# A change to a kernel

A Trainium2 kernel in raw Bass for eight cores. Each change is traced through the code before it is run; then its result is given, and at the end why.

## The inputs

From the reference program:

~~~python
kernel_name = 'mk_seq_preln_d1_jaxref_2048_1afed4'
def setup_inputs(seed: int = 0):
    np.random.seed(seed)
    _w = jnp.asarray
    def _L0_attn_setup():
        import jax, jax.numpy as jnp
        import numpy as np
        HEADS = 16
        key = jax.random.key(seed)
        ks = jax.random.split(key, 5)
        B, T, D = (2, 2048, 2048)
        s = 0.02
        return {'x': jax.random.normal(ks[0], (B, T, D), dtype=jnp.float32), 'Wq': jax.random.normal(ks[1], (D, D), dtype=jnp.float32) * s, 'Wk': jax.random.normal(ks[2], (D, D), dtype=jnp.float32) * s, 'Wv': jax.random.normal(ks[3], (D, D), dtype=jnp.float32) * s, 'Wo': jax.random.normal(ks[4], (D, D), dtype=jnp.float32) * s}
    _L0_attn_in = _L0_attn_setup()
    def _L0_ffn_setup():
        import jax, jax.numpy as jnp
        import numpy as np
        NORM_EPS = 1e-05
        def _quant_input(x):
            s = 127.0 / jnp.clip(jnp.max(jnp.abs(x), axis=-1, keepdims=True), 1e-05, None)
            return jnp.clip(jnp.round(x * s), -128.0, 127.0) / s
        def _rmsnorm(x, w, eps):
            return x * jax.lax.rsqrt(jnp.mean(x * x, axis=-1, keepdims=True) + eps) * w
        key = jax.random.key(seed)
        k0, k1, k2 = jax.random.split(key, 3)
        dim, hidden = (2048, 5632)
        x = jax.random.normal(k0, (4, 2048, dim), dtype=jnp.float32)
        w13 = jax.random.normal(k1, (2 * hidden, dim), dtype=jnp.float32) * 0.02
        w2 = jax.random.normal(k2, (dim, hidden), dtype=jnp.float32) * 0.02
        norm_w = jnp.ones((hidden,), dtype=jnp.float32)
        return {'x': x, 'w13': w13, 'w2': w2, 'norm_w': norm_w}
    _L0_ffn_in = _L0_ffn_setup()
    _d = {
        "L0_attn_x": _L0_attn_in["x"],
        "L0_attn_Wq": _L0_attn_in["Wq"],
        "L0_attn_Wk": _L0_attn_in["Wk"],
        "L0_attn_Wv": _L0_attn_in["Wv"],
        "L0_attn_Wo": _L0_attn_in["Wo"],
        "L0_ffn_w13": _L0_ffn_in["w13"],
        "L0_ffn_w2": _L0_ffn_in["w2"],
        "L0_ffn_norm_w": _L0_ffn_in["norm_w"],
    }
    _x0 = _d["L0_attn_x"]
    _d["L0_attn_x"] = jax.random.normal(jax.random.fold_in(jax.random.key(seed), 1), (4, 2048, 2048), dtype=_x0.dtype)
    del _x0
    return _d
~~~

## The kernel

This version passes the check below. Parts that the changes do not touch are left out, as marked.

~~~python
import contextlib
import numpy as np
import concourse.bass as bass
import concourse.mybir as mybir
from concourse.alu_op_type import AluOpType
from concourse.bass_utils import run_bass_kernel_spmd
F32 = mybir.dt.float32
BF16 = mybir.dt.bfloat16
AF = mybir.ActivationFunctionType
AX = mybir.AxisListType
ADD = AluOpType.add
SUB = AluOpType.subtract
MUL = AluOpType.mult
MAXOP = AluOpType.max
EPS = 1e-5
MAGIC = 12582912.0
RSCALE = 1.0 / 32.0
T, D, H, F = 2048, 2048, 16, 5632
TQ = T // 2
NB = T // 128
NQB = TQ // 128
DC = D // 128
FB = F // 128
NP = FB // 11
ISC = 1.0 / float(np.sqrt(T))
KIB = 1024
BASE = 16512
STEPS = []
# ... lines 29 to 32 left out
NS = len(STEPS)
FIRST = [k for k in range(NS) if STEPS[k][1] == STEPS[k][0] * 128]
PRE = []
for _b in range(NB):
    PRE.append([("V", 0, _b)])
    if _b % 4 == 3:
        PRE[_b].append(("K", 0, _b // 4))
        if _b // 4 < 2:
            PRE[_b].append(("Q", 0, _b // 4))
MAIN = []
for _h in range(H):
    m = []
    if _h < H - 1:
        m += [("K", _h + 1, 0), ("K", _h + 1, 2), ("Q", _h + 1, 0),
              ("Q", _h + 1, 1), ("K", _h + 1, 1), ("K", _h + 1, 3)]
        if _h % 4 == 0:
            m.insert(1, ("S", _h // 4, 0))
        g = _h // 4
        if g < 3 and _h % 4 < 3:
            lo, hi = ((0, 6), (6, 11), (11, 16))[_h % 4]
            m += [("V", g + 1, b) for b in range(lo, hi)]
    else:
        m += [("O", 0, 0), ("O", 1, 0)]
    MAIN.append(m)
UNITS = {"V": 16, "K": 16, "Q": 16, "S": 14, "O": 15}
TILES = [x for seg in PRE for x in seg] + [x for m in MAIN for x in m]
INDEX = {x: n for n, x in enumerate(TILES)}
def last_index(kind, a):
    return max(n for x, n in INDEX.items() if x[0] == kind and x[1] == a)
def fill_counts(h):
    total = sum(UNITS[x[0]] for x in MAIN[h])
    return [(k + 1) * total // NS - k * total // NS for k in range(NS)]
def tiles_done(h, k):
    upto = sum(fill_counts(h)[:k + 1])
    before = upto - fill_counts(h)[k]
    out, at = [], 0
    for x in MAIN[h]:
        at += UNITS[x[0]]
        if before < at <= upto:
            out.append(x)
    return out
FT = [(0, 0), (1, 0), (0, 1), (1, 1)]
# ... lines 75 to 77 left out
NT = len(FT)
LAST_OF_HALF = [max(t for t in range(NT) if FT[t][1] == hf) for hf in range(2)]
LAST_OF_FB = [max(t for t in range(NT) if FT[t][0] == fb) for fb in range(FB)]
def build_program():
    nc = bass.Bass("TRN2", target_bir_lowering=False)
    xt_d = nc.dram_tensor("xt", [T, D], F32, kind="ExternalInput").ap()
    wqk_d = nc.dram_tensor("wqk", [H, 128, 2 * D], F32, kind="ExternalInput").ap()
    wv_d = nc.dram_tensor("wv", [4, 128, DC * 512], F32, kind="ExternalInput").ap()
    wo_d = nc.dram_tensor("wo", [4, 128, DC * 512], F32, kind="ExternalInput").ap()
    w13_d = nc.dram_tensor("w13", [FB, 128, 2 * D], F32, kind="ExternalInput").ap()
    w2_d = nc.dram_tensor("w2", [4, 128, FB * 512], F32, kind="ExternalInput").ap()
    nw_d = nc.dram_tensor("nw", [128, FB], F32, kind="ExternalInput").ap()
    id_d = nc.dram_tensor("ident", [128, 128], F32, kind="ExternalInput").ap()
    mask_d = nc.dram_tensor("masks", [128, 256], F32, kind="ExternalInput").ap()
    out_d = nc.dram_tensor("out", [TQ, D], F32, kind="ExternalOutput").ap()
    x1sp_d = nc.dram_tensor("x1sp", [TQ, D], F32, kind="ExternalOutput").ap()
    def place(name, offset, cols, dtype):
        return nc.alloc_sbuf_tensor_at(name, [128, cols], dtype, offset=BASE + offset)
# ... lines 96 to 98 left out
    onesb = place("onesb", 1792, 128, BF16)
# ... lines 100 to 127 left out
    att = place("att", 68 * KIB, H * TQ, BF16)
    vt = [place("vt0", 100 * KIB, NB * 512, BF16), place("vt1", 132 * KIB, NB * 512, BF16)]
    wv = place("wv_sb", 116 * KIB, DC * 512, BF16)
    wqk = [place(f"wqk{i}", (148 + 8 * i) * KIB, 2 * D, BF16) for i in range(2)]
    qf = [place(f"qf{i}", (164 + 2 * i) * KIB, TQ, BF16) for i in range(2)]
    kf = [place(f"kf{i}", (168 + 4 * i) * KIB, T, BF16) for i in range(2)]
    pvu = [place(f"pvu{i}", (176 + 2 * i) * KIB, 512, F32) for i in range(2)]
    zs = [place(f"zs{i}", (180 + 2 * i) * KIB, 512, F32) for i in range(2)]
    rz = [place(f"rz{i}", (184 + 2 * i) * KIB, 512, F32) for i in range(2)]
    eb = [place(f"eb{i}", (188 + 2 * i) * KIB, 1024, BF16) for i in range(3)]
    xin = [place(f"xin{i}", (68 + 8 * i) * KIB, D, F32) for i in range(3)]
    xhat = [place(f"xhat{i}", (92 + 4 * i) * KIB, D, BF16) for i in range(2)]
    wo = [place("wo0", 100 * KIB, DC * 512, BF16), place("wo1", 116 * KIB, DC * 512, BF16),
          place("wo2", 36 * KIB, DC * 512, BF16), place("wo3", 52 * KIB, DC * 512, BF16)]
# ... lines 142 to 160 left out
    PS = es.enter_context(nc.psum_tensor("PS", [128, 4096], F32))
    PSb = PS[:].bitcast(BF16)
    sem = lambda name: es.enter_context(nc.semaphore(name))
    def bank(b, w=512):
        return PS[:, b * 512: b * 512 + w]
# ... lines 166 to 171 left out
    d_wqk = [sem(f"d_wqk{i}") for i in range(2)]
    d_wo = [sem(f"d_wo{i}") for i in range(4)]
# ... lines 174 to 176 left out
    d_w2 = [sem(f"d_w2{i}") for i in range(8)]
    d_x1r = [sem(f"d_x1r{i}") for i in range(8)]
    d_out = [sem(f"d_out{i}") for i in range(8)]
    g_acc = sem("g_acc")
    a_sd = sem("a_sd")
    a_xh = sem("a_xh")
    a_pj = sem("a_pj")
    a_exp = sem("a_exp")
# ... lines 185 to 192 left out
    v_rs = sem("v_rs")
    v_ev = sem("v_ev")
    v_mask = sem("v_mask")
    v_pvu = sem("v_pvu")
    v_att = sem("v_att")
    v_wo = sem("v_wo")
    v_st2 = sem("v_st2")
# ... lines 200 to 212 left out
    p_pj = sem("p_pj")
    p_s = sem("p_s")
    p_pv = sem("p_pv")
    p_wo = sem("p_wo")
# ... lines 217 to 222 left out
    NPASS = 4
    AHEAD, FIRST_RUN, LAST_RUN = 10, 4, 11
    def out_tile(idx):
        p, b = divmod(idx, 8)
        return 2 * (p // 2) + b // 4, (p % 2) * 4 + b % 4
    def pass_order(p):
        if p == 0:
            order = [(f, b) for f in range(AHEAD) for b in range(4)]
            order += [(f, b) for f in range(AHEAD) for b in (4, 5)]
            order += [(f, b) for f in range(AHEAD) for b in (6, 7)]
        else:
            order = [(f, b) for b in range(8) for f in range(FIRST_RUN)]
        order += [(f, b) for f in range(AHEAD if p == 0 else FIRST_RUN, FB - LAST_RUN)
                  for b in range(8)]
        return order + [(f, b) for b in range(8) for f in range(FB - LAST_RUN, FB)]
    blk = es.enter_context(nc.Block())
    @blk.sync
    def sync_program(sy):
# ... lines 241 to 243 left out
        for b in range(1, NB):
            if b >= 3:
                sy.wait_ge(a_xh, b - 2)
            if b == 4:
                sy.dma_start(identf[:], id_d[:]).then_inc(d_const, 16)
                sy.dma_start(masks[:], mask_d[:]).then_inc(d_const, 16)
                sy.dma_start(nw[:], nw_d[:]).then_inc(d_const, 16)
            sy.dma_start(xin[b % 3][:], xt_d[b * 128:(b + 1) * 128, :]).then_inc(d_x[b % 3], 16)
        sy.wait_ge(p_pj, max(last_index("K", H - 1), last_index("Q", H - 1)) + 1)
        for tc in range(2):
            sy.dma_start(x1s[tc][:], xt_d[tc * 128:(tc + 1) * 128, :]).then_inc(d_xr[tc], 16)
        sy.wait_ge(p_s, H * NS)
        sy.dma_start(x1s[2][:], xt_d[256:384, :]).then_inc(d_xr[2], 16)
        for tc in range(NQB):
            sy.wait_ge(v_wo, 4 * tc + 4)
# ... lines 259 to 284 left out
    def gpsimd_program(g):
        g.dma_start(identb[:], id_d[:]).then_inc(d_constb, 16)
        for q in range(4):
            g.dma_start(wv[:, q * 2048:(q + 1) * 2048],
                        wv_d[0][:, q * 2048:(q + 1) * 2048]).then_inc(d_wv0[q], 16)
        g.dma_start(wqk[0][:], wqk_d[0]).then_inc(d_wqk[0], 16)
        g.wait_ge(p_pj, 8)
        g.dma_start(wqk[1][:], wqk_d[1]).then_inc(d_wqk[1], 16)
        g.wait_ge(p_pj, last_index("V", 0) + 1)
        g.dma_start(wv[:], wv_d[1]).then_inc(d_wv, 16)
        for h in range(2, H):
            g.wait_ge(p_pj, max(last_index("K", h - 2), last_index("Q", h - 2)) + 1)
            g.dma_start(wqk[h % 2][:], wqk_d[h]).then_inc(d_wqk[h % 2], 16)
            if h in (4, 8):
                g.wait_ge(p_pj, last_index("V", h // 4) + 1)
                g.dma_start(wv[:], wv_d[h // 4 + 1]).then_inc(d_wv, 16)
            if h == 12:
                g.wait_ge(p_pj, last_index("V", 3) + 1)
                g.dma_start(wo[1][:], wo_d[1]).then_inc(d_wo[1], 16)
            if h == 13:
                g.wait_ge(p_pv, 12 * NS)
                g.dma_start(wo[0][:], wo_d[0]).then_inc(d_wo[0], 16)
        g.wait_ge(p_pj, max(last_index("K", H - 1), last_index("Q", H - 1)) + 1)
        g.dma_start(wo[2][:], wo_d[2]).then_inc(d_wo[2], 16)
        g.dma_start(wo[3][:], wo_d[3]).then_inc(d_wo[3], 16)
        g.wait_ge(p_pv, H * NS)
        g.dma_start(slab[0][:], w13_d[0]).then_inc(d_w13[0], 16)
        g.wait_ge(v_att, 2 * H)
        g.dma_start(slab[1][:], w13_d[1]).then_inc(d_w13[1], 16)
        g.wait_ge(p_t2, 2 * NQB)
        g.dma_start(slab[2][:], w13_d[2]).then_inc(d_w13[2], 16)
        g.dma_start(slab[3][:], w13_d[3]).then_inc(d_w13[3], 16)
        def load_w2(q, el, k):
            g.dma_start(w2s[4 * el + k][:], w2_d[2 * q + el][:, k * 5632:(k + 1) * 5632]
                        ).then_inc(d_w2[4 * el + k], 16)
# ... lines 320 to 355 left out
    def tensor_program(t):
        def project(n):
            kind, a, b = TILES[n]
            pb = n % 2
            if n >= 2:
                t.wait_ge(a_pj, n - 1)
            if kind == "V":
                if a > 0:
                    t.wait_ge(d_wv, 16 * a)
                else:
                    t.wait_ge(v_ev, 2 * b + 2)
                for c in range(DC):
                    if a == 0 and c % 4 == 0:
                        t.wait_ge(d_wv0[c // 4], 16)
                    ins = t.matmul(bank(pb), lnx[:, c * T + b * 128:c * T + b * 128 + 128],
                                   wv[:, c * 512:c * 512 + 512], start=(c == 0), stop=(c == DC - 1))
                    if c == DC - 1:
                        ins.then_inc(p_pj, 1)
                    yield
            elif kind in ("K", "Q"):
                t.wait_ge(d_wqk[a % 2], 16 * (a // 2 + 1))
                if a == 0:
                    t.wait_ge(v_ev, 8 * b + 8)
                w0 = D if kind == "K" else 0
                for c in range(DC):
                    ins = t.matmul(bank(pb), wqk[a % 2][:, w0 + c * 128:w0 + c * 128 + 128],
                                   lnx[:, c * T + b * 512:c * T + b * 512 + 512],
                                   start=(c == 0), stop=(c == DC - 1))
                    if c == DC - 1:
                        ins.then_inc(p_pj, 1)
                    yield
            elif kind == "S":
                t.wait_ge(a_pj, last_index("V", a) + 1)
                k = 0
                for hh in range(4):
                    for i in range(1, NQB):
                        for blkno in (i, NQB + i):
                            ins = t.matmul(PS[:, pb * 512 + hh * 8:pb * 512 + hh * 8 + 8],
                                           vt[a % 2][:, blkno * 512 + hh * 128:blkno * 512 + hh * 128 + 128],
                                           ind[:, i * 8:i * 8 + 8],
                                           start=(k == 0), stop=(k == 55), skip_group_check=True)
                            k += 1
                            if k == 56:
                                ins.then_inc(p_pj, 1)
                            if k % 4 == 0:
                                yield
            else:
                t.wait_ge(d_wo[a], 16)
                t.wait_ge(v_att, 2 * (H - 2) + 1)
                for c in range(DC - 1):
                    t.matmul(bank(pb), att[:, c * TQ:c * TQ + 128],
                             wo[a][:, c * 512:c * 512 + 512], start=(c == 0), stop=False)
                    yield
        def transposes1(b):
            t.wait_ge(a_xh, b + 1)
            if b >= 2:
                t.wait_ge(v_ev, 2 * b - 2)
            for half in range(2):
                bo = (4 + 2 * (b % 2) + half) * 1024
                for i in range(8):
                    c = half * 8 + i
                    ins = t.transpose(PSb[:, bo + i * 128:bo + i * 128 + 128],
                                      xhat[b % 2][:, c * 128:c * 128 + 128], identb[:])
                ins.then_inc(p_t, 1)
# ... lines 420 to 428 left out
                    pass
                n += 1
        def fill_stream(first):
            for m in range(first, len(TILES)):
                yield from project(m)
        stream = fill_stream(n)
        for h in range(H):
            hh, vb = h % 4, vt[(h // 4) % 2]
            for k, (i, lo, hi) in enumerate(STEPS):
                K = h * NS + k
                w = hi - lo
                half = lo // 512
                if k == 0:
                    t.wait_ge(a_pj, max(last_index("K", h), last_index("Q", h)) + 1)
                    if h % 4 == 0:
                        t.wait_ge(a_pj, last_index("V", h // 4) + 1)
                t.wait_ge(a_exp, K)
                t.matmul(bank(2, w), kf[h % 2][:, i * 128:i * 128 + 128],
                         qf[h % 2][:, lo:hi], start=True, stop=True)
                t.matmul(bank(3, w), kf[h % 2][:, TQ + i * 128:TQ + i * 128 + 128],
                         qf[h % 2][:, lo:hi], start=True, stop=True).then_inc(p_s, 1)
                for _ in range(fill_counts(h)[k]):
                    next(stream)
                t.wait_ge(a_exp, K + 1)
                if i == 0 and h >= 1:
                    t.wait_ge(v_pvu, 2 * h - 1 + half)
                o0 = lo - half * 512
                last = (i == (3 if half == 0 else 7))
                e = eb[K % 3]
                for x in range(2):
                    t.matmul(PS[:, (4 + half) * 512 + o0:(4 + half) * 512 + o0 + w],
                             vb[:, (x * NQB + i) * 512 + hh * 128:(x * NQB + i) * 512 + hh * 128 + 128],
                             e[:, x * 512:x * 512 + w], start=(i == 0 and x == 0), stop=(last and x == 1))
                for x in range(2):
                    ins = t.matmul(PS[:, (6 + half) * 512 + o0:(6 + half) * 512 + o0 + w],
                                   onesb[:], e[:, x * 512:x * 512 + w],
                                   start=(i == 0 and x == 0), stop=(last and x == 1))
                ins.then_inc(p_pv, 1)
        def transposes2(tc):
            t.wait_ge(v_xqr, tc + 1)
            if tc >= 2:
                t.wait_ge(v_xq, 2 * tc - 2)
            else:
                t.wait_ge(v_pvu, 2 * H)
            for half in range(2):
                bo = (4 + 2 * (tc % 2) + half) * 1024
                for i in range(8):
                    c = half * 8 + i
                    ins = t.transpose(PSb[:, bo + i * 128:bo + i * 128 + 128],
                                      xq[tc % 2][:, c * 128:c * 128 + 128], identb[:])
                ins.then_inc(p_t2, 1)
        for tc in range(NQB):
            for e in range(4):
                n = tc * 4 + e
                t.wait_ge(d_wo[e], 16)
                if n in (2, 3):
                    t.wait_ge(a_exp, H * NS)
                if n >= 4:
                    t.wait_ge(v_wo, n - 3)
                for c in range(DC - 1 if n < 2 else 0, DC):
                    if c == DC - 1:
                        t.wait_ge(v_att, 2 * H - 1 if tc < 4 else 2 * H)
                    elif c == 0:
                        t.wait_ge(v_att, 2 * H - 3 if tc < 4 else 2 * H - 2)
                    ins = t.matmul(bank(n % 4), att[:, c * TQ + tc * 128:c * TQ + tc * 128 + 128],
                                   wo[e][:, c * 512:c * 512 + 512], start=(c == 0), stop=(c == DC - 1))
                ins.then_inc(p_wo, 1)
            if 1 <= tc < NQB - 1:
                transposes2(tc - 1)
        def stats_transposes(hf, b0):
            t.wait_ge(v_mx, LAST_OF_HALF[hf] + 1)
            for j in range(4):
                t.transpose(PS[:, b0 * 512 + j * 128:b0 * 512 + j * 128 + 128],
                            mxacc[:, hf * 512 + j * 128:hf * 512 + j * 128 + 128], identf[:])
            t.wait_ge(g_acc, LAST_OF_HALF[hf] + 1)
            for j in range(4):
                ins = t.transpose(PS[:, (b0 + 1) * 512 + j * 128:(b0 + 1) * 512 + j * 128 + 128],
                                  sqacc[:, hf * 512 + j * 128:hf * 512 + j * 128 + 128], identf[:])
            ins.then_inc(p_st, 1)
        def broadcast(hf, b0):
            t.wait_ge(v_dg, hf + 1)
            t.matmul(bank(b0), onesf[:], dg[:], start=True, stop=True).then_inc(p_bc, 1)
# ... lines 511 to 571 left out
    def scalar_program(s):
        def evacuate(x):
            kind, a, b = x
            n = INDEX[x]
            pb = n % 2
            s.wait_ge(p_pj, n + 1)
            if kind == "V":
                s.activation(vt[a % 2][:, b * 512:b * 512 + 512], bank(pb), AF.Copy).then_inc(a_pj, 1)
            elif kind == "K":
                s.activation(kf[a % 2][:, b * 512:b * 512 + 512], bank(pb), AF.Copy).then_inc(a_pj, 1)
            elif kind == "Q":
                s.activation(qf[a % 2][:, b * 512:b * 512 + 512], bank(pb), AF.Copy).then_inc(a_pj, 1)
            else:
                if a >= 2:
                    s.wait_ge(v_pvu, 8 * (a - 1))
                s.activation(vsuf[a % 2][:], bank(pb, 32), AF.Copy).then_inc(a_pj, 1)
# ... lines 588 to 601 left out
        for h in range(H):
            for k, (i, lo, hi) in enumerate(STEPS):
                K = h * NS + k
                w = hi - lo
                s.wait_ge(p_s, K + 1)
                if k in FIRST:
                    s.wait_ge(v_mask, h * NQB + i + 1)
                if K >= 3:
                    s.wait_ge(p_pv, K - 2)
                src = PS[:, 1024:2048].rearrange("p (x w) -> p x w", x=2)[:, :, 0:w]
                dst = eb[K % 3][:].rearrange("p (x w) -> p x w", x=2)[:, :, 0:w]
                s.activation(dst, src, AF.Exp, scale=ISC).then_inc(a_exp, 1)
                if h < H - 1:
                    for x in tiles_done(h, k):
                        evacuate(x)
        for tc in range(NQB):
            s.wait_ge(v_st2, tc + 1)
# ... lines 619 to 626 left out
        def square(ti):
            fb, hf = FT[ti]
            s.wait_ge(v_g, ti + 1)
            if ti >= 2:
                s.wait_ge(g_acc, ti - 1)
                s.wait_ge(v_mx, ti - 1)
            s.activation(sq[ti % 2][:], arena[:, fb * TQ + hf * 512:fb * TQ + hf * 512 + 512],
                         AF.Square).then_inc(a_sq, 1)
# ... lines 635 to 650 left out
    def vector_program(v):
# ... lines 652 to 663 left out
        def evac_t1(b):
            for half in range(2):
                v.wait_ge(p_t, 2 * b + half + 1)
                bo = (4 + 2 * (b % 2) + half) * 1024
                v.tensor_copy(lnx3[:, half * 8:half * 8 + 8, b * 128:b * 128 + 128],
                              PSb[:, bo:bo + 1024].rearrange("p (c w) -> p c w", w=128)).then_inc(v_ev, 1)
        def moments(x, i, landed):
            for e in range(4):
                landed(e)
                v.bn_stats(bst[i][:, 6 * e:6 * e + 6], x[:, e * 512:e * 512 + 512])
            v.drain()
            return v.bn_aggr(mv[i], bst[i][:])
        def shift_scale(i):
            v.reciprocal(rstd[i], sd[i])
            v.drain()
            return v.scalar_tensor_tensor(nmr[i], mv[i][:, 0:1], -1.0, rstd[i], op0=MUL, op1=MUL)
# ... lines 680 to 691 left out
        evac_t1(NB - 1)
        v.wait_ge(d_const, 48)
        v.tensor_tensor(nw2[:], nw[:], nw[:], op=MUL)
        def head_sums(h, half):
            g = h // 4
            last = 6 if half == 0 else NS - 1
            v.wait_ge(p_pv, h * NS + last + 1)
            if h % 4 == 0:
                v.wait_ge(a_pj, INDEX[("S", g, 0)] + 1)
            suf = vsuf[g % 2][:, (h % 4) * 8 + half * 4:(h % 4) * 8 + half * 4 + 4]
            v.tensor_tensor(pvu[half][:].rearrange("p (j w) -> p j w", w=128),
                            bank(4 + half).rearrange("p (j w) -> p j w", w=128),
                            suf.unsqueeze(2).to_broadcast([128, 4, 128]), op=ADD)
            v.tensor_tensor(zs[half][:].rearrange("p (j w) -> p j w", w=128),
                            bank(6 + half).rearrange("p (j w) -> p j w", w=128),
                            cnt[:, half * 4:half * 4 + 4].unsqueeze(2).to_broadcast([128, 4, 128]),
                            op=ADD).then_inc(v_pvu, 1)
        def head_recip(half, piece):
            if piece == 0:
                v.drain()
            v.reciprocal(rz[half][:, piece * 256:piece * 256 + 256],
                         zs[half][:, piece * 256:piece * 256 + 256])
        def head_out(h, half):
            v.drain()
            v.tensor_tensor(att[:, h * TQ + half * 512:h * TQ + half * 512 + 512],
                            pvu[half][:], rz[half][:], op=MUL).then_inc(v_att, 1)
        mask3 = masks[:].rearrange("p (x w) -> p x w", x=2)
        for h in range(H):
            for k, (i, lo, hi) in enumerate(STEPS):
                if k not in FIRST:
                    continue
                v.wait_ge(p_s, h * NS + k + 1)
                s3 = PS[:, 1024:2048].rearrange("p (x w) -> p x w", x=2)[:, :, 0:128]
                v.tensor_tensor(s3, s3, mask3, op=MUL).then_inc(v_mask, 1)
                if i == 0 and h >= 1:
                    head_sums(h - 1, 1)
                elif i in (1, 2) and h >= 1:
                    head_recip(1, i - 1)
                elif i == 3 and h >= 1:
                    head_out(h - 1, 1)
                elif i == 4:
                    head_sums(h, 0)
                elif i in (5, 6):
                    head_recip(0, i - 5)
                elif i == 7:
                    head_out(h, 0)
        head_sums(H - 1, 1)
        head_recip(1, 0)
        head_recip(1, 1)
        head_out(H - 1, 1)
        def evac_t2(tc):
            xq3 = xqfm[:].rearrange("p (c w) -> p c w", w=TQ)
            for half in range(2):
                v.wait_ge(p_t2, 2 * tc + half + 1)
                bo = (4 + 2 * (tc % 2) + half) * 1024
                v.tensor_copy(xq3[:, half * 8:half * 8 + 8, tc * 128:tc * 128 + 128],
                              PSb[:, bo:bo + 1024].rearrange("p (c w) -> p c w", w=128)).then_inc(v_xq, 1)
        def row_scale(tc):
            v.wait_ge(a_y, tc + 1)
            v.reduce_max(mx1, yb[:], axis=AX.X, apply_absolute_value=True)
            v.drain()
            v.tensor_scalar(rs1[:, tc:tc + 1], mx1, EPS, 1.0 / 127.0, op0=MAXOP, op1=MUL)
            v.drain()
            v.reciprocal(s1[tc % 2], rs1[:, tc:tc + 1]).then_inc(v_s1, 1)
        def round_row(tc):
            v.wait_ge(a_z, tc + 1)
            if tc >= 2:
                v.wait_ge(p_t2, 2 * tc - 2)
            v.tensor_scalar(xq[tc % 2][:], yb[:], MAGIC, MAGIC, op0=ADD, op1=SUB).then_inc(v_xqr, 1)
        for tc in range(NQB):
            x1 = x1s[tc % 3]
            for e in range(4):
                n = tc * 4 + e
                v.wait_ge(p_wo, n + 1)
                v.wait_ge(d_xr[tc % 3], 16 * (tc // 3 + 1))
                v.tensor_tensor(x1[:, e * 512:e * 512 + 512], bank(n % 4),
                                x1[:, e * 512:e * 512 + 512], op=ADD).then_inc(v_wo, 1)
                if tc >= 1 and e == 0:
                    row_scale(tc - 1)
# ... lines 771 to 786 left out
        def gate(ti):
            fb, hf = FT[ti]
            g0 = arena[:, fb * TQ + hf * 512:fb * TQ + hf * 512 + 512]
            v.wait_ge(a_r, ti + 1)
            v.wait_ge(p_f, 2 * ti + 2)
            v.tensor_tensor(ut[ti % 2][:], bank(2 * (ti % 4) + 1), rt[ti % 2][:], op=MUL).then_inc(v_u, 1)
            if ti >= 1 and ti - 1 != LAST_OF_HALF[0]:
                peak(ti - 1)
            v.wait_ge(v_u, ti + 1)
            v.tensor_tensor(g0, ut[ti % 2][:], rt[ti % 2][:], op=MUL).then_inc(v_g, 1)
        def peak(ti):
            fb, hf = FT[ti]
            acc = mxacc[:, hf * 512:hf * 512 + 512]
            v.wait_ge(a_sq, ti + 1)
            if fb == 0:
                v.tensor_scalar(acc, sq[ti % 2][:], nw2[:, 0:1], None, op0=MUL).then_inc(v_mx, 1)
            else:
                v.wait_ge(v_mx, ti)
                v.scalar_tensor_tensor(acc, sq[ti % 2][:], nw2[:, fb:fb + 1], acc,
                                       op0=MUL, op1=MAXOP).then_inc(v_mx, 1)
# ... lines 807 to 833 left out
        def spread(hf, b0):
            v.wait_ge(p_bc, hf + 1)
            v.tensor_copy(sbc[:, hf * 512:hf * 512 + 512], bank(b0)).then_inc(v_bc, 1)
        nq = [0]
        def quantize(hf, f0, f1):
            for f in range(f0, f1 + 1):
                g0 = lambda x: arena[:, x * TQ + hf * 512:x * TQ + hf * 512 + 512]
                if f < f1:
                    v.scalar_tensor_tensor(zt[(hf * FB + f) % 3][:], g0(f), nw[:, f:f + 1],
                                           sbc[:, hf * 512:hf * 512 + 512], op0=MUL, op1=MUL)
                if f > f0:
                    v.drain()
                    v.tensor_scalar(g0(f - 1), zt[(hf * FB + f - 1) % 3][:], MAGIC, MAGIC,
                                    op0=ADD, op1=SUB).then_inc(v_q, 1)
                    nq[0] += 1
        def result(idx):
            tc = out_tile(idx)[1]
            v.wait_ge(p_o, idx + 1)
            v.wait_ge(d_x1r[idx % 8], 16 * (idx // 8 + 1))
            v.scalar_tensor_tensor(ot[idx % 8][:], bank(idx % 8), rs2[:, tc:tc + 1],
                                   ot[idx % 8][:], op0=MUL, op1=ADD).then_inc(v_o, 1)
# ... lines 855 to 883 left out
_PROG = []
def _get_prog():
    if not _PROG:
        _PROG.append(build_program())
    return _PROG[0]
def make_inputs(x, Wq, Wk, Wv, Wo, w13, w2, norm_w, n_cores=8):
    def rows_to_partitions(w, n):
        c = w.shape[0] // 128
        return np.ascontiguousarray(
            w.reshape(c, 128, w.shape[1] // n, n).transpose(2, 1, 0, 3)
        ).reshape(w.shape[1] // n, 128, c * n)
    wqk = np.ascontiguousarray(np.concatenate(
        [rows_to_partitions(Wq, 128), rows_to_partitions(Wk, 128)], axis=2))
    wv = rows_to_partitions(Wv, 512)
    wo = rows_to_partitions(Wo, 512)
# ... lines 899 to 935 left out
~~~

## The check

Each version is built for the chip and then run in the instruction-level simulator with its race detector on. The run must end, and the outputs must be finite and agree with the reference within bounds. A version can fail by a data race, a semaphore race, a deadlock, NaN or inf, wrong values, a read of memory that it has not written, or a refusal by the build. The simulator fills memory that was never written with NaN and refuses most reads of bytes that still belong to an earlier tile. The race detector takes semaphore waits and drains, with what follows from them, as order. Queue order serves between TensorE's matmuls and transposes, except in the row-tile case below; on another engine it does not order a compute instruction's write after an earlier compute instruction's read, whatever the distance. It also counts as data races, when nothing orders them, two engines on one PSUM bank and 32-partition quadrant, reads included; two matmuls from different row tiles of one tiling mode into one bank and quadrant; and two Pool instructions in which different Q7 cores both read or both write the same 16 partitions, the cores being counted from each operand's start partition. A wait on an engine's compute instruction covers its earlier compute instructions. Most reads of SBUF or PSUM bytes last written under another tensor's name are refused, padding included.

## Change 1, to the kernel above

~~~diff
--- before.py
+++ after.py
@@ -35,33 +35,54 @@
 PRE = []
 for _b in range(NB):
     PRE.append([("V", 0, _b)])
-    if _b % 4 == 3:
-        PRE[_b].append(("K", 0, _b // 4))
-        if _b // 4 < 2:
-            PRE[_b].append(("Q", 0, _b // 4))
+    PRE[_b] += {3: [("K", 0, 0), ("Q", 0, 0)], 7: [("Q", 0, 1)], 11: [("K", 0, 2)]}.get(_b, [])
+UNITS = {"V": 16, "K": 16, "Q": 16, "S": 14, "O": 15, "Z": 2}
+FILL = NS - 1
 MAIN = []
 for _h in range(H):
-    m = []
+    m = [("K", _h, 1), ("K", _h, 3)]
+    if _h % 4 == 0:
+        m.append(("S", _h // 4, 0))
     if _h < H - 1:
-        m += [("K", _h + 1, 0), ("K", _h + 1, 2), ("Q", _h + 1, 0),
-              ("Q", _h + 1, 1), ("K", _h + 1, 1), ("K", _h + 1, 3)]
-        if _h % 4 == 0:
-            m.insert(1, ("S", _h // 4, 0))
-        g = _h // 4
-        if g < 3 and _h % 4 < 3:
-            lo, hi = ((0, 6), (6, 11), (11, 16))[_h % 4]
-            m += [("V", g + 1, b) for b in range(lo, hi)]
+        m += [("K", _h + 1, 0), ("K", _h + 1, 2), ("Q", _h + 1, 0), ("Q", _h + 1, 1)]
+        if _h // 4 < 3:
+            m += [("V", _h // 4 + 1, b) for b in range(4 * (_h % 4), 4 * (_h % 4) + 4)]
     else:
-        m += [("O", 0, 0), ("O", 1, 0)]
+        m.append(("O", 0, 0))
+    total = sum(UNITS[x[0]] for x in m)
+    for step, z in ((8, ("Z", _h, 0)), (2, ("Z", _h - 1, 1))):
+        at = 0
+        while sum(UNITS[x[0]] for x in m[:at]) * FILL < step * total:
+            at += 1
+        if z[1] >= 0:
+            m.insert(at, z)
     MAIN.append(m)
-UNITS = {"V": 16, "K": 16, "Q": 16, "S": 14, "O": 15}
+MAIN[H - 1].append(("Z", H - 1, 1))
 TILES = [x for seg in PRE for x in seg] + [x for m in MAIN for x in m]
 INDEX = {x: n for n, x in enumerate(TILES)}
+CLEARED = {x: 1 + sum(y[0] not in "ZO" for y in TILES[:n]) for n, x in enumerate(TILES)}
+def z_count(x):
+    return 2 * x[1] + x[2] + 1
 def last_index(kind, a):
     return max(n for x, n in INDEX.items() if x[0] == kind and x[1] == a)
+def last_cleared(kind, a):
+    return CLEARED[TILES[last_index(kind, a)]]
+def proj_bank(n):
+    return 7 if n == len(TILES) - 1 else n % 2
+def wo_bank(n):
+    return (n % 4) ^ proj_bank(INDEX[("O", 0, 0)])
 def fill_counts(h):
-    total = sum(UNITS[x[0]] for x in MAIN[h])
-    return [(k + 1) * total // NS - k * total // NS for k in range(NS)]
+    total = sum(UNITS[x[0]] for x in MAIN[h] if x != ("Z", H - 1, 1))
+    if h < H - 1:
+        upto = [k * total // FILL for k in range(FILL + 1)]
+    else:
+        own = 2 * UNITS["K"] + UNITS["Z"]
+        upto = [k * own // 6 for k in range(6)] + [own + k * (total - own) // 5 for k in range(6)]
+    return [upto[k + 1] - upto[k] for k in range(FILL)] + [0]
+def acc_count(K, half):
+    h, k = divmod(K, NS)
+    per = [sum(STEPS[j][1] // 512 == half for j in range(n)) for n in (k, NS)]
+    return h * per[1] + per[0]
 def tiles_done(h, k):
     upto = sum(fill_counts(h)[:k + 1])
     before = upto - fill_counts(h)[k]
@@ -135,6 +156,9 @@
     zs = [place(f"zs{i}", (180 + 2 * i) * KIB, 512, F32) for i in range(2)]
     rz = [place(f"rz{i}", (184 + 2 * i) * KIB, 512, F32) for i in range(2)]
     eb = [place(f"eb{i}", (188 + 2 * i) * KIB, 1024, BF16) for i in range(3)]
+    csum = [place(f"csum{i}", (194 + 2 * i) * KIB, 512, F32) for i in range(2)]
+    zhi = [place(f"zhi{i}", (198 + 2 * i) * KIB, 512, BF16) for i in range(2)]
+    zlo = [place(f"zlo{i}", (199 + 2 * i) * KIB, 512, BF16) for i in range(2)]
     xin = [place(f"xin{i}", (68 + 8 * i) * KIB, D, F32) for i in range(3)]
     xhat = [place(f"xhat{i}", (92 + 4 * i) * KIB, D, BF16) for i in range(2)]
     wo = [place("wo0", 100 * KIB, DC * 512, BF16), place("wo1", 116 * KIB, DC * 512, BF16),
@@ -177,6 +201,9 @@
     d_w2 = [sem(f"d_w2{i}") for i in range(8)]
     d_x1r = [sem(f"d_x1r{i}") for i in range(8)]
     d_out = [sem(f"d_out{i}") for i in range(8)]
+    g_sum = sem("g_sum")
+    g_sumh = sem("g_sumh")
+    g_hl = sem("g_hl")
     g_acc = sem("g_acc")
     a_sd = sem("a_sd")
     a_xh = sem("a_xh")
@@ -193,6 +220,9 @@
     v_rs = sem("v_rs")
     v_ev = sem("v_ev")
     v_mask = sem("v_mask")
+    v_sum = sem("v_sum")
+    v_hl = sem("v_hl")
+    v_z = sem("v_z")
     v_pvu = sem("v_pvu")
     v_att = sem("v_att")
     v_wo = sem("v_wo")
@@ -249,7 +279,7 @@
                 sy.dma_start(masks[:], mask_d[:]).then_inc(d_const, 16)
                 sy.dma_start(nw[:], nw_d[:]).then_inc(d_const, 16)
             sy.dma_start(xin[b % 3][:], xt_d[b * 128:(b + 1) * 128, :]).then_inc(d_x[b % 3], 16)
-        sy.wait_ge(p_pj, max(last_index("K", H - 1), last_index("Q", H - 1)) + 1)
+        sy.wait_ge(p_pj, last_index("K", H - 1) + 1)
         for tc in range(2):
             sy.dma_start(x1s[tc][:], xt_d[tc * 128:(tc + 1) * 128, :]).then_inc(d_xr[tc], 16)
         sy.wait_ge(p_s, H * NS)
@@ -292,9 +322,22 @@
         g.dma_start(wqk[1][:], wqk_d[1]).then_inc(d_wqk[1], 16)
         g.wait_ge(p_pj, last_index("V", 0) + 1)
         g.dma_start(wv[:], wv_d[1]).then_inc(d_wv, 16)
-        for h in range(2, H):
-            g.wait_ge(p_pj, max(last_index("K", h - 2), last_index("Q", h - 2)) + 1)
-            g.dma_start(wqk[h % 2][:], wqk_d[h]).then_inc(d_wqk[h % 2], 16)
+        def column_sums(h, k):
+            i, lo, hi = STEPS[k]
+            K = h * NS + k
+            done = acc_count(K, 0)
+            e = eb[K % 3]
+            a = csum[0][:, lo:hi]
+            g.wait_ge(a_exp, K + 1)
+            if i == 0:
+                g.wait_ge(g_hl, h)
+                g.tensor_tensor(a, e[:, 0:hi - lo], e[:, 512:512 + hi - lo], op=ADD).then_inc(g_sum, 2)
+            else:
+                g.wait_ge(g_sum, 2 * done)
+                g.tensor_tensor(a, a, e[:, 0:hi - lo], op=ADD).then_inc(g_sum, 1)
+                g.wait_ge(g_sum, 2 * done + 1)
+                g.tensor_tensor(a, a, e[:, 512:512 + hi - lo], op=ADD).then_inc(g_sum, 1)
+        for h in range(H):
             if h in (4, 8):
                 g.wait_ge(p_pj, last_index("V", h // 4) + 1)
                 g.dma_start(wv[:], wv_d[h // 4 + 1]).then_inc(d_wv, 16)
@@ -304,10 +347,20 @@
             if h == 13:
                 g.wait_ge(p_pv, 12 * NS)
                 g.dma_start(wo[0][:], wo_d[0]).then_inc(d_wo[0], 16)
-        g.wait_ge(p_pj, max(last_index("K", H - 1), last_index("Q", H - 1)) + 1)
+            for k in (0, 2, 4, 6):
+                column_sums(h, k)
+            if h >= 1:
+                g.wait_ge(p_pj, INDEX[("Z", h - 1, 0)] + 1)
+            g.wait_ge(g_sum, 2 * acc_count(h * NS + NS, 0))
+            g.tensor_copy(zhi[0][:], csum[0][:]).then_inc(g_sumh, 1)
+            g.wait_ge(g_sumh, h + 1)
+            g.tensor_tensor(zlo[0][:], csum[0][:], zhi[0][:], op=SUB).then_inc(g_hl, 1)
+            g.wait_ge(p_pj, last_index("K", h) + 1)
+            if h + 2 < H:
+                g.dma_start(wqk[h % 2][:], wqk_d[h + 2]).then_inc(d_wqk[h % 2], 16)
         g.dma_start(wo[2][:], wo_d[2]).then_inc(d_wo[2], 16)
         g.dma_start(wo[3][:], wo_d[3]).then_inc(d_wo[3], 16)
-        g.wait_ge(p_pv, H * NS)
+        g.wait_ge(p_pj, INDEX[("Z", H - 1, 1)] + 1)
         g.dma_start(slab[0][:], w13_d[0]).then_inc(d_w13[0], 16)
         g.wait_ge(v_att, 2 * H)
         g.dma_start(slab[1][:], w13_d[1]).then_inc(d_w13[1], 16)
@@ -356,9 +409,13 @@
     def tensor_program(t):
         def project(n):
             kind, a, b = TILES[n]
-            pb = n % 2
+            pb = proj_bank(n)
             if n >= 2:
-                t.wait_ge(a_pj, n - 1)
+                x = TILES[n - 2]
+                if x[0] == "Z":
+                    t.wait_ge(v_z, z_count(x))
+                else:
+                    t.wait_ge(a_pj, CLEARED[x])
             if kind == "V":
                 if a > 0:
                     t.wait_ge(d_wv, 16 * a)
@@ -385,7 +442,7 @@
                         ins.then_inc(p_pj, 1)
                     yield
             elif kind == "S":
-                t.wait_ge(a_pj, last_index("V", a) + 1)
+                t.wait_ge(a_pj, last_cleared("V", a))
                 k = 0
                 for hh in range(4):
                     for i in range(1, NQB):
@@ -399,13 +456,26 @@
                                 ins.then_inc(p_pj, 1)
                             if k % 4 == 0:
                                 yield
+            elif kind == "Z":
+                sums(a, b, bank(pb))
+                yield
+                yield
             else:
                 t.wait_ge(d_wo[a], 16)
-                t.wait_ge(v_att, 2 * (H - 2) + 1)
+                t.wait_ge(v_att, 2 * (H - 2))
                 for c in range(DC - 1):
+                    if c == DC - 2:
+                        t.wait_ge(v_att, 2 * (H - 2) + 1)
                     t.matmul(bank(pb), att[:, c * TQ:c * TQ + 128],
                              wo[a][:, c * 512:c * 512 + 512], start=(c == 0), stop=False)
                     yield
+        def sums(h, half, out):
+            if half == 0:
+                t.wait_ge(g_hl, h + 1)
+            else:
+                t.wait_ge(v_hl, h + 1)
+            t.matmul(out, onesb[:], zhi[half][:], start=True, stop=False)
+            t.matmul(out, onesb[:], zlo[half][:], start=False, stop=True).then_inc(p_pj, 1)
         def transposes1(b):
             t.wait_ge(a_xh, b + 1)
             if b >= 2:
@@ -429,26 +499,39 @@
                     pass
                 n += 1
         def fill_stream(first):
-            for m in range(first, len(TILES)):
+            for m in range(first, len(TILES) - 1):
                 yield from project(m)
         stream = fill_stream(n)
+        def scores(h, k):
+            i, lo, hi = STEPS[k]
+            K = h * NS + k
+            w = hi - lo
+            if k == 0:
+                t.wait_ge(a_pj, max(CLEARED[("K", h, 0)], CLEARED[("K", h, 2)], CLEARED[("Q", h, 0)]))
+            elif k == 1:
+                t.wait_ge(a_pj, CLEARED[("Q", h, 1)])
+            elif k == FIRST[4]:
+                t.wait_ge(a_pj, last_cleared("K", h))
+            if K >= 2:
+                t.wait_ge(a_exp, K - 1)
+            b0 = 2 + 4 * (K % 2)
+            t.matmul(bank(b0, w), kf[h % 2][:, i * 128:i * 128 + 128],
+                     qf[h % 2][:, lo:hi], start=True, stop=True)
+            t.matmul(bank(b0 + 1, w), kf[h % 2][:, TQ + i * 128:TQ + i * 128 + 128],
+                     qf[h % 2][:, lo:hi], start=True, stop=True).then_inc(p_s, 1)
+        scores(0, 0)
         for h in range(H):
             hh, vb = h % 4, vt[(h // 4) % 2]
             for k, (i, lo, hi) in enumerate(STEPS):
                 K = h * NS + k
                 w = hi - lo
                 half = lo // 512
-                if k == 0:
-                    t.wait_ge(a_pj, max(last_index("K", h), last_index("Q", h)) + 1)
-                    if h % 4 == 0:
-                        t.wait_ge(a_pj, last_index("V", h // 4) + 1)
-                t.wait_ge(a_exp, K)
-                t.matmul(bank(2, w), kf[h % 2][:, i * 128:i * 128 + 128],
-                         qf[h % 2][:, lo:hi], start=True, stop=True)
-                t.matmul(bank(3, w), kf[h % 2][:, TQ + i * 128:TQ + i * 128 + 128],
-                         qf[h % 2][:, lo:hi], start=True, stop=True).then_inc(p_s, 1)
+                if K + 1 < H * NS:
+                    scores((K + 1) // NS, (K + 1) % NS)
                 for _ in range(fill_counts(h)[k]):
                     next(stream)
+                if k == 0 and h % 4 == 0:
+                    t.wait_ge(a_pj, last_cleared("V", h // 4))
                 t.wait_ge(a_exp, K + 1)
                 if i == 0 and h >= 1:
                     t.wait_ge(v_pvu, 2 * h - 1 + half)
@@ -456,13 +539,10 @@
                 last = (i == (3 if half == 0 else 7))
                 e = eb[K % 3]
                 for x in range(2):
-                    t.matmul(PS[:, (4 + half) * 512 + o0:(4 + half) * 512 + o0 + w],
-                             vb[:, (x * NQB + i) * 512 + hh * 128:(x * NQB + i) * 512 + hh * 128 + 128],
-                             e[:, x * 512:x * 512 + w], start=(i == 0 and x == 0), stop=(last and x == 1))
-                for x in range(2):
-                    ins = t.matmul(PS[:, (6 + half) * 512 + o0:(6 + half) * 512 + o0 + w],
-                                   onesb[:], e[:, x * 512:x * 512 + w],
-                                   start=(i == 0 and x == 0), stop=(last and x == 1))
+                    ins = t.matmul(PS[:, (4 + half) * 512 + o0:(4 + half) * 512 + o0 + w],
+                                   vb[:, (x * NQB + i) * 512 + hh * 128:(x * NQB + i) * 512 + hh * 128 + 128],
+                                   e[:, x * 512:x * 512 + w], start=(i == 0 and x == 0),
+                                   stop=(last and x == 1))
                 ins.then_inc(p_pv, 1)
         def transposes2(tc):
             t.wait_ge(v_xqr, tc + 1)
@@ -477,22 +557,28 @@
                     ins = t.transpose(PSb[:, bo + i * 128:bo + i * 128 + 128],
                                       xq[tc % 2][:, c * 128:c * 128 + 128], identb[:])
                 ins.then_inc(p_t2, 1)
+        def output(n, c0, c1):
+            tc, e = divmod(n, 4)
+            t.wait_ge(d_wo[e], 16)
+            if n >= 4 and c0 == 0:
+                t.wait_ge(v_wo, n - 3)
+            for c in range(c0, c1):
+                if c == DC - 1:
+                    t.wait_ge(v_att, 2 * H - 1 if tc < 4 else 2 * H)
+                elif c == 0:
+                    t.wait_ge(v_att, 2 * H - 3 if tc < 4 else 2 * H - 2)
+                ins = t.matmul(bank(wo_bank(n)), att[:, c * TQ + tc * 128:c * TQ + tc * 128 + 128],
+                               wo[e][:, c * 512:c * 512 + 512], start=(c == 0), stop=(c == DC - 1))
+            if c1 == DC:
+                ins.then_inc(p_wo, 1)
+        t.wait_ge(v_z, 2 * H - 1)
+        output(1, 0, DC - 1)
+        sums(H - 1, 1, bank(proj_bank(len(TILES) - 1)))
+        output(2, 0, DC - 1)
+        output(3, 0, DC - 1)
         for tc in range(NQB):
             for e in range(4):
-                n = tc * 4 + e
-                t.wait_ge(d_wo[e], 16)
-                if n in (2, 3):
-                    t.wait_ge(a_exp, H * NS)
-                if n >= 4:
-                    t.wait_ge(v_wo, n - 3)
-                for c in range(DC - 1 if n < 2 else 0, DC):
-                    if c == DC - 1:
-                        t.wait_ge(v_att, 2 * H - 1 if tc < 4 else 2 * H)
-                    elif c == 0:
-                        t.wait_ge(v_att, 2 * H - 3 if tc < 4 else 2 * H - 2)
-                    ins = t.matmul(bank(n % 4), att[:, c * TQ + tc * 128:c * TQ + tc * 128 + 128],
-                                   wo[e][:, c * 512:c * 512 + 512], start=(c == 0), stop=(c == DC - 1))
-                ins.then_inc(p_wo, 1)
+                output(4 * tc + e, DC - 1 if tc == 0 else 0, DC)
             if 1 <= tc < NQB - 1:
                 transposes2(tc - 1)
         def stats_transposes(hf, b0):
@@ -573,7 +659,7 @@
         def evacuate(x):
             kind, a, b = x
             n = INDEX[x]
-            pb = n % 2
+            pb = proj_bank(n)
             s.wait_ge(p_pj, n + 1)
             if kind == "V":
                 s.activation(vt[a % 2][:, b * 512:b * 512 + 512], bank(pb), AF.Copy).then_inc(a_pj, 1)
@@ -608,11 +694,14 @@
                     s.wait_ge(v_mask, h * NQB + i + 1)
                 if K >= 3:
                     s.wait_ge(p_pv, K - 2)
-                src = PS[:, 1024:2048].rearrange("p (x w) -> p x w", x=2)[:, :, 0:w]
+                    s.wait_ge(g_sum, 2 * acc_count(K - 2, 0))
+                    s.wait_ge(v_sum, acc_count(K - 2, 1))
+                b0 = 2 + 4 * (K % 2)
+                src = PS[:, b0 * 512:b0 * 512 + 1024].rearrange("p (x w) -> p x w", x=2)[:, :, 0:w]
                 dst = eb[K % 3][:].rearrange("p (x w) -> p x w", x=2)[:, :, 0:w]
                 s.activation(dst, src, AF.Exp, scale=ISC).then_inc(a_exp, 1)
-                if h < H - 1:
-                    for x in tiles_done(h, k):
+                for x in tiles_done(h, k):
+                    if x[0] not in "ZO":
                         evacuate(x)
         for tc in range(NQB):
             s.wait_ge(v_st2, tc + 1)
@@ -692,23 +781,44 @@
         evac_t1(NB - 1)
         v.wait_ge(d_const, 48)
         v.tensor_tensor(nw2[:], nw[:], nw[:], op=MUL)
-        def head_sums(h, half):
+        def column_sums(h, k):
+            i, lo, hi = STEPS[k]
+            K = h * NS + k
+            e = eb[K % 3]
+            a = csum[1][:, lo - 512:hi - 512]
+            v.wait_ge(a_exp, K + 1)
+            v.drain()
+            if i == 0:
+                v.tensor_tensor(a, e[:, 0:hi - lo], e[:, 512:512 + hi - lo], op=ADD).then_inc(v_sum, 1)
+            else:
+                v.tensor_tensor(a, a, e[:, 0:hi - lo], op=ADD)
+                v.drain()
+                v.tensor_tensor(a, a, e[:, 512:512 + hi - lo], op=ADD).then_inc(v_sum, 1)
+        def high_low(h):
+            if h >= 1:
+                v.wait_ge(p_pj, INDEX[("Z", h - 1, 1)] + 1)
+            v.drain()
+            v.tensor_copy(zhi[1][:], csum[1][:])
+            v.drain()
+            v.tensor_tensor(zlo[1][:], csum[1][:], zhi[1][:], op=SUB).then_inc(v_hl, 1)
+        def head_pv(h, half):
             g = h // 4
-            last = 6 if half == 0 else NS - 1
-            v.wait_ge(p_pv, h * NS + last + 1)
+            v.wait_ge(p_pv, h * NS + (7 if half == 0 else NS))
             if h % 4 == 0:
-                v.wait_ge(a_pj, INDEX[("S", g, 0)] + 1)
+                v.wait_ge(a_pj, CLEARED[("S", g, 0)])
             suf = vsuf[g % 2][:, (h % 4) * 8 + half * 4:(h % 4) * 8 + half * 4 + 4]
             v.tensor_tensor(pvu[half][:].rearrange("p (j w) -> p j w", w=128),
                             bank(4 + half).rearrange("p (j w) -> p j w", w=128),
-                            suf.unsqueeze(2).to_broadcast([128, 4, 128]), op=ADD)
+                            suf.unsqueeze(2).to_broadcast([128, 4, 128]), op=ADD).then_inc(v_pvu, 1)
+        def head_z(h, half):
+            n = INDEX[("Z", h, half)]
+            v.wait_ge(p_pj, n + 1)
             v.tensor_tensor(zs[half][:].rearrange("p (j w) -> p j w", w=128),
-                            bank(6 + half).rearrange("p (j w) -> p j w", w=128),
+                            bank(proj_bank(n)).rearrange("p (j w) -> p j w", w=128),
                             cnt[:, half * 4:half * 4 + 4].unsqueeze(2).to_broadcast([128, 4, 128]),
-                            op=ADD).then_inc(v_pvu, 1)
+                            op=ADD).then_inc(v_z, 1)
         def head_recip(half, piece):
-            if piece == 0:
-                v.drain()
+            v.drain()
             v.reciprocal(rz[half][:, piece * 256:piece * 256 + 256],
                          zs[half][:, piece * 256:piece * 256 + 256])
         def head_out(h, half):
@@ -716,26 +826,42 @@
             v.tensor_tensor(att[:, h * TQ + half * 512:h * TQ + half * 512 + 512],
                             pvu[half][:], rz[half][:], op=MUL).then_inc(v_att, 1)
         mask3 = masks[:].rearrange("p (x w) -> p x w", x=2)
+        def mask(K):
+            if K % NS not in FIRST:
+                return
+            v.wait_ge(p_s, K + 1)
+            b0 = 2 + 4 * (K % 2)
+            s3 = PS[:, b0 * 512:b0 * 512 + 1024].rearrange("p (x w) -> p x w", x=2)[:, :, 0:128]
+            v.tensor_tensor(s3, s3, mask3, op=MUL).then_inc(v_mask, 1)
+        mask(0)
         for h in range(H):
             for k, (i, lo, hi) in enumerate(STEPS):
-                if k not in FIRST:
-                    continue
-                v.wait_ge(p_s, h * NS + k + 1)
-                s3 = PS[:, 1024:2048].rearrange("p (x w) -> p x w", x=2)[:, :, 0:128]
-                v.tensor_tensor(s3, s3, mask3, op=MUL).then_inc(v_mask, 1)
-                if i == 0 and h >= 1:
-                    head_sums(h - 1, 1)
-                elif i in (1, 2) and h >= 1:
-                    head_recip(1, i - 1)
-                elif i == 3 and h >= 1:
+                if h * NS + k + 1 < H * NS:
+                    mask(h * NS + k + 1)
+                if lo >= 512:
+                    column_sums(h, k)
+                if k == 0 and h >= 1:
+                    head_pv(h - 1, 1)
+                elif k == 2 and h >= 1:
+                    head_recip(0, 1)
+                    head_out(h - 1, 0)
+                elif k == 4 and h >= 1:
+                    head_z(h - 1, 1)
+                    head_recip(1, 0)
+                elif k == 6 and h >= 1:
+                    head_recip(1, 1)
                     head_out(h - 1, 1)
-                elif i == 4:
-                    head_sums(h, 0)
-                elif i in (5, 6):
-                    head_recip(0, i - 5)
-                elif i == 7:
-                    head_out(h, 0)
-        head_sums(H - 1, 1)
+                elif k == 7:
+                    head_pv(h, 0)
+                elif k == 10:
+                    head_z(h, 0)
+                    head_recip(0, 0)
+                elif k == 11:
+                    high_low(h)
+        head_recip(0, 1)
+        head_out(H - 1, 0)
+        head_pv(H - 1, 1)
+        head_z(H - 1, 1)
         head_recip(1, 0)
         head_recip(1, 1)
         head_out(H - 1, 1)
@@ -764,7 +890,7 @@
                 n = tc * 4 + e
                 v.wait_ge(p_wo, n + 1)
                 v.wait_ge(d_xr[tc % 3], 16 * (tc // 3 + 1))
-                v.tensor_tensor(x1[:, e * 512:e * 512 + 512], bank(n % 4),
+                v.tensor_tensor(x1[:, e * 512:e * 512 + 512], bank(wo_bank(n)),
                                 x1[:, e * 512:e * 512 + 512], op=ADD).then_inc(v_wo, 1)
                 if tc >= 1 and e == 0:
                     row_scale(tc - 1)
~~~

### Trace

1. The diff, hunk by hunk.
- PRE: K(0,0), Q(0,0) after V3; Q(0,1) after V7; K(0,2) after V11.
- MAIN: K(h,1), K(h,3) move into head h; new "Z" tiles go in by unit position; one O tile remains, in head 15; Z(15,1) ends TILES.
- Helpers: CLEARED counts non-Z, non-O tiles; proj_bank, wo_bank, fill_counts, acc_count.
- SBUF: csum, zhi, zlo at 194 to 202 KiB. Semaphores: g_sum, g_sumh, g_hl, v_sum, v_hl, v_z.
- sync and gpsimd: waits on p_pj re-aimed; Pool sums half 0 of the columns.
- tensor: Z matmuls on p_pj, scores one step ahead in banks 2/3 and 6/7, `output` and a new tail.
- scalar: exp from two bank pairs, further waits; evacuation skips Z and O.
- vector: sums of half 1, head_pv, head_z, mask ahead, new tail; wo_bank in the x1 add.

2. Space. csum is 512 F32, 2 KiB each, at 194 and 196; zhi and zlo are 1 KiB each at 198 to 202. eb ends at 188+6 = 194. The end is 16512 + 202*1024 = 223360 bytes, below 224 KiB = 229376. The new names meet no printed neighbour of the attention phase.

3. STEPS is left out; `last = 6 if half == 0 else NS - 1`, the key (0, 2, 4, 6) and `i == (3 if half == 0 else 7)` fit NS = 12, with half 0 at k = 0, 2, 4, 6. FILL = 11.

4. Do the three eb slots survive their new readers? Exp K writes eb[K % 3] after `g_sum >= 2 * acc_count(K - 2, 0)` and `v_sum >= acc_count(K - 2, 1)`. At K = 3, steps 0 and up are counted: acc_count(1,0) = 1, so g_sum >= 2, which step 0 supplies with one increment of 2. For step 2, done = 1: wait 2, add, wait 3, add, giving 4. The readers of step K-3 are covered, and `p_pv >= K - 2` covers PE.

5. Does Pool reuse csum[0] too early? Its first write in head h waits `g_hl >= h`, incremented by the zlo subtraction that read csum[0] last. zhi is rewritten only after that same wait and after p_pj shows Z(h-1,0). On Vector, `v.drain()` precedes each column sum, and high_low drains between its copy and subtraction. All operands of Pool are SBUF, as the Trainium skill's PSUM page requires.

6. Scores banks. `b0 = 2 + 4 * (K % 2)`: scores K waits `a_exp >= K - 1`, so exp K-2, last reader of that pair, has finished; its mask precedes that exp through v_mask. The first use of 6/7, at K = 1, follows V(0,15) on PE, which waited `v_ev >= 32`; the last transpose evacuation is therefore over. The accumulators in banks 4 and 5 restart only after `v_pvu >= 2h - 1 + half`, and head_pv increments in the order (h,0), (h,1).

7. Projection readiness. scores(h,8) waits for K(h,3) to be evacuated. It is issued in step k = 7, while K(h,1), K(h,3) lie in the first part of the fill, and Scalar evacuates after exp of an earlier step. For head 15, own = 34 units are consumed by k = 5. scores(h+1,0) is issued at k = 11, with all fill done at k = 10. These waits can be met.

8. Vector reuse. pvu[0] is read by head_out(h-1,0) at k = 2 and rewritten at k = 7; the column sums between them drain. zs[0] is read at k = 2, rewritten at k = 10, again with drains between. rz writes follow a drain in head_recip. That closes the write-after-read question on this engine.

9. Head 15 of MAIN by hand. m = [K(15,1), K(15,3), O(0,0)], since 15 % 4 is 3 and no S enters. total = 16+16+15 = 47. For step 8 the loop runs while sum*11 < 376: sums 0, 16, 32 give 0, 176, 352, all below; sum 47 gives 517. So at = 3 and Z(15,0) goes after O. For step 2, the threshold is 94: at = 1, and Z(14,1) goes after K(15,1). Result: K1, Z(14,1), K3, O, Z(15,0), then Z(15,1).

10. Let L = len(TILES). INDEX of O is L-3, of Z(15,0) L-2, of Z(15,1) L-1. Do p_pj counts still equal INDEX + 1 after O? V, K, Q increment p_pj at `c == DC - 1`, S at `k == 56`, Z in `sums` by `.then_inc(p_pj, 1)`. The O branch has only `t.matmul(bank(pb), att[...], ..., stop=False)` and `yield`; no increment. Earlier this was harmless because both O tiles stood last and nothing waited on p_pj past them.

11. Values therefore: K(15,3) brings p_pj to L-3, O leaves L-3, Z(15,0) brings L-2. The waiter is head_z(15,0) on Vector at k = 10: `v.wait_ge(p_pj, n + 1)` with n = L-2, needing L-1. The only further increment is that of Z(15,1).

12. Can Z(15,1) be issued? fill_stream stops at `len(TILES) - 1`, so it comes from `sums(H - 1, 1, ...)` in the tail, after `t.wait_ge(v_z, 2 * H - 1)`, that is 31. v_z counts head_z calls in the order (0,0), (0,1), ..., (14,1), (15,0): the 31st is head_z(15,0). PE waits for Vector's head_z(15,0), Vector waits for PE's Z(15,1). Moreover `sums` for half 1 waits `v_hl >= 16`, from high_low(15) at k = 11, behind the same Vector wait.

13. Could another increment help? Scalar, Pool and sync only wait on p_pj in the printed lines; p_pj is a PE semaphore. The left-out PE lines before the head loop sit by the PRE loop, whose earlier counts must equal INDEX for `s.wait_ge(p_pj, n + 1)` to mean its own tile. Gpsimd has the same gap: `g.wait_ge(p_pj, INDEX[("Z", H - 1, 1)] + 1)` asks for L, while all tiles together give L-1.

14. Remaining places. O's `v_att >= 28` and 29 are met by head_out(14,0) at k = 2 of head 15, before the O units begin at k = 6, so that wait does not stop it. wo_bank puts n = 0 on O's bank.

15. Weighing. Slots, banks, drains and earlier heads' counts close. The uncounted O tile makes a certain cycle between `v.wait_ge(p_pj, n + 1)` for Z(15,0) and `t.wait_ge(v_z, 2 * H - 1)`, on every schedule. No earlier race was found in printed lines. The forecast is a hang in head 15.

Verdict before the run: it deadlocks (chance of passing: 4 in 100).

### Result

The version deadlocked.

~~~text
DeadlockException: Deadlock detected!
simulate(): machine quiescent with 5 timeline(s) still parked — deadlock:
  Core 0: DVE waits for PE, PE waits for DVE.
  Core 0: DVE is stuck at I-14302 (EventSemaphore, just before kernel.py:835): p_s (Sem194) is 23 and must be >= 24. PE I-2422 (Matmult, kernel.py:520) would add 1, but comes 8 instructions after I-2414, where PE is stuck; 168 more instructions would add to it.
  Core 0: PE is stuck at I-2414 (EventSemaphore, just before kernel.py:427): v_z (Sem175) is 2 and must be >= 3. DVE I-14310 (TensorTensor, kernel.py:816) would add 1, but comes 8 instructions after I-14302, where DVE is stuck; 29 more instructions would add to it.
  Core 0: ACT is stuck at I-12016 (EventSemaphore, just before kernel.py:665): p_pj (Sem193) is 43 and must be >= 44. PE I-2437 (Matmult, kernel.py:427) would add 1, but comes 23 instructions after I-2414, where PE is stuck; 152 more instructions would add to it.
  Core 0: SP is stuck at I-172 (EventSemaphore, just before kernel.py:284): p_pj (Sem193) is 43 and must be >= 194. PE I-2437 (Matmult, kernel.py:427) would add 1, but comes 23 instructions after I-2414, where PE is stuck; 152 more instructions would add to it.
  Core 0: PL is stuck at I-402 (EventSemaphore, just before kernel.py:334): a_exp (Sem161) is 23 and must be >= 25. ACT I-12023 (Activation, kernel.py:702) would add 1, but comes 7 instructions after I-12016, where ACT is stuck; 168 more instructions would add to it.
~~~

## Trying a fix

DVE waits for `p_s` 24 in `mask(23)`, at head 1, k = 10. PE waits for `v_z` 3: tile 43, V(1,7), reuses the bank of tile 41, Z(1,0). MAIN[1] holds 164 units and V(1,7) begins with unit 149; `10 * total // FILL` is 149, so PE starts it in the k = 9 fill, before `scores(1, 11)`. The added `elif k == 10:` puts `head_z(h, 0)` behind that mask: a cycle. ACT's `p_pj` 44 is V(1,7) itself; SP and PL wait downstream. The read must precede `mask(23)`; k = 9 supplies that without moving tiles. Trace steps 10 to 13 found a separate miscount, hidden here: O adds nothing to `p_pj`, so Z(15,0) gives 195 where 196 is awaited. O's last matmul must count.

~~~diff
--- before.py
+++ after.py
@@ -467,6 +467,8 @@
                     if c == DC - 2:
                         t.wait_ge(v_att, 2 * (H - 2) + 1)
-                    t.matmul(bank(pb), att[:, c * TQ:c * TQ + 128],
-                             wo[a][:, c * 512:c * 512 + 512], start=(c == 0), stop=False)
+                    ins = t.matmul(bank(pb), att[:, c * TQ:c * TQ + 128],
+                                   wo[a][:, c * 512:c * 512 + 512], start=(c == 0), stop=False)
+                    if c == DC - 2:
+                        ins.then_inc(p_pj, 1)
                     yield
         def sums(h, half, out):
@@ -854,5 +856,5 @@
                 elif k == 7:
                     head_pv(h, 0)
-                elif k == 10:
+                elif k == 9:
                     head_z(h, 0)
                     head_recip(0, 0)
~~~

At k = 9 the mask needs only `scores(h, 10)`, issued before the PE fill that blocked. Z(h,0) is issued by k = 9 in heads 0 to 14. In head 15 it comes at k = 10, which PE reaches without DVE's later steps. Drains still guard `zs` and `rz`. O raises `p_pj` to 195, Z(15,0) to 196, Z(15,1) to 197; `CLEARED` is unaffected. The tail and left-out placements remain the risk, but the printed waits close. Chance of passing: 82 in 100.

The patched version passed the check.

The run confirms that both hunks together complete the simulated check; the patched version was not run on a chip. Neither hunk was tested alone: the first run stopped before the O tile. The patch cures the cycle, since Vector clears Z(1,0) before it asks for scores(1,11). In head 15 Z(15,0) comes in the k = 10 fill, so Vector's k = 9 wait holds back mask(191), but neither that fill nor what PE issues before it needs mask(191).

## Why change 1 failed

Both waits sit in in-order streams, so neither engine can pass its own. Before the change `project` waited for its bank only on `a_pj`, raised by Scalar's copies, which need no later scores. A chip would hang too (not run); the Trainium skill's hang page lists unsatisfiable semaphore waits. For O, the rule is that a wait of INDEX + 1 needs one increment per tile; formerly no printed wait counted past the O tiles.

The trace in hindsight. The forecast of a deadlock was right, but its place was not the reported one: steps 10 to 12 found a later hang at the uncounted O tile, while the run stopped in head 1.

Step 7, "These waits can be met": false. In head 1 PE parks in the k = 9 fill, so scores(1,11) and scores(2,0) are never issued; the step left out the v_z wait in `project`.

Step 15, "Slots, banks, drains and earlier heads' counts close", "on every schedule" and "The forecast is a hang in head 15": false; V(1,7)'s wait for its bank is never met in head 1, so no schedule reaches the O tile.

The O fault stands in the code of the failing version but was not reached: p_pj would stop at L-2 where head_z(15,0) needs L-1. The patched version lacks it, through `ins.then_inc(p_pj, 1)` at `c == DC - 2`. Step 3 inferred STEPS from printed lines; p_s 23 and a_exp 23 agree with 12 steps a head.

To carry over. When a fill stream gains tiles that another engine clears, compute for each head the step in which the next tile of the same bank (here two places later) starts, and check that the clearing engine gets to its read of the bank without a wait on something the filling engine issues only after that start.
